# A change to a kernel

A Trainium2 kernel in raw Bass. Each change is traced through the code before it is run; then its result is given, and at the end why.

## The inputs

The reference program's inputs, by name, type and shape:

~~~text
x: float32 [128, 64, 512]
adj: float32 [64, 64]
L0_gnn_weight: float32 [512, 512]
L0_gnn_bias: float32 [512]
L1_gnn_Wq: float32 [512, 512]
L1_gnn_Wk: float32 [512, 512]
L1_gnn_Wv: float32 [512, 512]
L2_gnn_w_qkv: float32 [512, 1536]
L2_gnn_w_proj: float32 [512, 512]
L2_gnn_b_proj: float32 [512]
L2_gnn_ln_gamma: float32 [512]
L2_gnn_ln_beta: float32 [512]
L3_gnn_Wq: float32 [512, 512]
L3_gnn_bq: float32 [512]
L3_gnn_Wk: float32 [512, 512]
L3_gnn_bk: float32 [512]
L3_gnn_Wv: float32 [512, 512]
L3_gnn_bv: float32 [512]
~~~

## The kernel

This version passes the check below. Parts that the changes do not touch are left out, as marked.

~~~python
from contextlib import ExitStack
import concourse.bass as bass
from concourse import mybir
F32, F16 = mybir.dt.float32, mybir.dt.float16
ALU = mybir.AluOpType
ACT = mybir.ActivationFunctionType
AX = mybir.AxisListType
P = 128
LN_EPS = 1e-5
WS = 16.0
PS = 64.0
TINY = 1e-30
def counts(value):
    return not isinstance(value, int) or value > 0
def gnn_kernel(nc, x, adj, w0, b0, wq1, wk1, wv1, wqkv2, wp2, bp2, gam2, bet2,
               wq3, bq3, wk3, bk3, wv3, bv3, out):
    G, N, D = x.shape
    H = 8
    HD = D // H
    NT = 4
    NC = D // P
    ROWS = NT * P
    GROUPS = G * N // ROWS
    B2 = P // N
    NJ = H // 2
    assert N == HD == 64 and D == 512 and B2 == 2 and NC == NT == 4
    SCALE = HD ** -0.5
    x_rows = x.rearrange("g n d -> (g n) d")
    y_rows = out.rearrange("g n d -> (g n) d")
    with ExitStack() as ctx:
        def sb(name, shape, dt):
            return ctx.enter_context(nc.sbuf_tensor(name, shape, dt))
        def bank(name):
            return ctx.enter_context(nc.psum_tensor(name, [P, D], F32))
        def sem(name):
            return ctx.enter_context(nc.semaphore(name))
# ... lines 37 to 46 left out
        ht_a_hi, ht_a_lo = (sb(f"ht_a_{s}", [P, NC, ROWS], F16) for s in ("hi", "lo"))
# ... lines 48 to 67 left out
        NL = 5
# ... lines 69 to 82 left out
        NB, NPJ, NW, NS = 26, 28, 24, 8
        NB_HI, NP_HI, NW_HI = 16, 24, 20
        J_ADJ, J_PROJ0, J_T1, J_M1 = 0, 4, 8, 12
        J_REL, J_SSQ, J_V1, J_OUT1 = 17, 19, (16, 18, 20, 21), 22
        J_Q = {2: 0, 3: 16}
        J_K = {2: 4, 3: 20}
        J_V = {2: 8, 3: 24}
        J_PR2 = 12
        HI_Q, HI_K, HI_V = {2: 0, 3: 12}, {2: 4, 3: 16}, {2: 8, 3: 20}
        PV_ORDER = [("pt", 0), ("pt", 1), ("pv", 0), ("pt", 2), ("pv", 1), ("pt", 3), ("pv", 2), ("pv", 3)]
        J_PT, J_PV = ([PV_ORDER.index((what, t)) for t in range(NT)] for what in ("pt", "pv"))
        J_S = {2: 0, 3: 4}
        def is_group(g, number):
            return isinstance(g, int) and g == number
        def w_turned(L, g):
            if L == 3:
                return NW * g + 12
            return 0 if is_group(g, 0) else NW * g - 8
        def w_attended(L, g):
            return NW * g + (4 if L == 2 else 16 if is_group(g, GROUPS - 1) else 20)
        def w_turned_hi(L, g):
            if L == 3:
                return NW_HI * g + 12
            return 0 if is_group(g, 0) else NW_HI * g - 4
        def w_attended_hi(L, g):
            return NW_HI * g + (4 if L == 2 else 16 if is_group(g, GROUPS - 1) else 20)
# ... lines 109 to 116 left out
        b_done, b_hi, b_lo = sem("b_done"), sem("b_hi"), sem("b_lo")
        p_done, p_hi, p_lo = sem("p_done"), sem("p_hi"), sem("p_lo")
        w_done, w_hi_s, w_lo_s = sem("w_done"), sem("w_hi_s"), sem("w_lo_s")
        s_done, s_read = sem("s_done"), sem("s_read")
# ... lines 121 to 148 left out
        CONVERSIONS = len(converted) + 2 * NC
# ... lines 150 to 153 left out
        def _(sp):
            for b in range(B2):
                sp.dma_start(adj_row[b * N:(b + 1) * N, :], adj).then_inc(adj_in, 16)
            def load_rows(g):
                for t in range(NT):
                    if counts(NB * (g - 1) + J_OUT1 + t + 1):
                        sp.wait_ge(b_lo, NB * (g - 1) + J_OUT1 + t + 1)
                    sp.dma_start(x_in[:, t, :], x_rows[bass.ds(g * ROWS + t * P, P), :]).then_inc(x_loaded[t], 16)
            def store_rows(g):
                for t in range(NT):
                    sp.wait_ge(w_lo_s, w_attended(3, g) + J_PV[t] + 1)
                    sp.dma_start(y_rows[bass.ds(g * ROWS + t * P, P), :], x_late[:, t, :]).then_inc(y_stored[t], 16)
# ... lines 166 to 191 left out
        def _(pe):
            def passes(dst, pairs, first=True, last=True):
                n = 0
                for lhs, rhs in pairs:
                    for a, b in ((0, 0), (0, 1), (1, 0)):
                        mm = pe.matmul(dst, lhs[a], rhs[b], start=(n == 0),
                                       stop=(n == 3 * len(pairs) - 1))
                        n += 1
                return mm
# ... lines 201 to 204 left out
            def conv_w0():
                pe.wait_ge(conv_lo, 1)
            def multiply_m1(fc):
                if fc == 0:
                    pe.wait_ge(stage_in[1], 16)
                    pe.wait_ge(stage_in[2], 16)
                for ec in range(NC):
                    mm = pe.matmul(prod[fc][:, :], x_late[:, ec, fc * P:(fc + 1) * P], work[:, ec, :],
                                   start=(ec == 0), stop=(ec == NC - 1))
                mm.then_inc(setup_pe, 1)
            def conv_m1():
                pe.wait_ge(conv_lo, C_M1 + NC)
            def turn_v1():
                pe.wait_ge(stage_in[0], 32)
                pe.wait_ge(conv_lo, C_M1 + 2)
                for dc in range(NC):
                    for ec in range(NC):
                        mm = pe.transpose(turned[dc][:, ec * P:(ec + 1) * P], x_mid[:, ec, dc * P:(dc + 1) * P],
                                          ident[:, :])
                mm.then_inc(setup_pe, 1)
            def conv_v1():
                pe.wait_ge(conv_lo, C_V1 + NC)
            def set_up_done():
                pe.wait_ge(conv_lo, conv_count["Q3"])
            def conv_all():
                pe.wait_ge(conv_lo, CONVERSIONS)
            def b_bank(g, j):
                if counts(NB * g + j - 1):
                    pe.wait_ge(b_lo, NB * g + j - 1)
                return bank_b[j % 2]
            def adj0(g, t):
                dst = b_bank(g, J_ADJ + t)
                pe.wait_ge(h_ready[0], 4 * g + t + 1)
                for c in range(NC):
                    mm = pe.matmul(dst[:, c * P:(c + 1) * P], h_b[:, t % 2, c * P:(c + 1) * P], adj_norm_t[:, :],
                                   start=(c == 0), stop=(c == NC - 1), skip_group_check=True)
                mm.then_inc(b_done, 1)
            def rows_product(dst, w, ht, t):
                return passes(dst[:, :], [((ht[0][:, c, t * P:(t + 1) * P], ht[1][:, c, t * P:(t + 1) * P]),
                                           (w_hi[w][:, c, :], w_lo[w][:, c, :])) for c in range(NC)])
            def cols_product(dst, w, ht, oc):
                s = slice(oc * P, (oc + 1) * P)
                return passes(dst[:, :], [((w_hi[w][:, c, s], w_lo[w][:, c, s]),
                                           (ht[0][:, c, :], ht[1][:, c, :])) for c in range(NC)])
            HT_B, HT_A = (ht_b_hi, ht_b_lo), (ht_a_hi, ht_a_lo)
            def proj0(g, t):
                dst = b_bank(g, J_PROJ0 + t)
                pe.wait_ge(b_lo, NB * g + J_ADJ + t + 1)
                rows_product(dst, "W0", HT_B, t).then_inc(b_done, 1)
            def turn1(g, t):
                dst = b_bank(g, J_T1 + t)
                pe.wait_ge(h_ready[1], 4 * g + t + 1)
                for c in range(NC):
                    mm = pe.transpose(dst[:, c * P:(c + 1) * P], h_b[:, t % 2, c * P:(c + 1) * P], ident[:, :])
                mm.then_inc(b_done, 1)
            def query1(g, c):
                dst = b_bank(g, J_M1 + c)
                if c == 0:
                    pe.wait_ge(b_lo, NB * g + J_T1 + NT)
                cols_product(dst, "M1", HT_B, c).then_inc(b_done, 1)
            def relation1(g):
                dst = b_bank(g, J_REL)
                pe.wait_ge(b_lo, NB * g + J_M1 + NC)
                n = 0
                for t in range(NT):
                    s = slice(t * P, (t + 1) * P)
                    for c in range(NC):
                        for k, q in ((ht_b_hi, qb_hi), (ht_b_hi, qb_lo), (ht_b_lo, qb_hi)):
                            mm = pe.matmul(dst[:, s], k[:, c, s], q[:, c, s], start=(n == 0),
                                           stop=(n == 3 * NC * NT - 1), skip_group_check=True)
                            n += 1
                mm.then_inc(b_done, 1)
            def square_sum1(g):
                dst = b_bank(g, J_SSQ)
                pe.wait_ge(sq_ready, g + 1)
                for t in range(NT):
                    mm = pe.matmul(dst[:, t:t + 1], rel_sq[:, t, :], ones[:, :], start=(t == 0),
                                   stop=(t == NT - 1), skip_group_check=True)
                mm.then_inc(b_done, 1)
            def value1(g, t):
                rows_product(b_bank(g, J_V1[t]), "V1", HT_B, t).then_inc(b_done, 1)
            def out1(g, t):
                dst = b_bank(g, J_OUT1 + t)
                pe.wait_ge(rello_ready, g + 1)
                pe.wait_ge(b_lo, NB * g + J_V1[t] + 1)
                passes(dst[:, :], [((rel_hi[:, t, :], rel_lo[:, t, :]),
                                    (vb_hi[:, t, :], vb_lo[:, t, :]))]).then_inc(b_done, 1)
            def w_bank(job, t):
                if counts(job - 1):
                    pe.wait_ge(w_lo_s, job - 1)
                return bank_w[t % 2]
            def p_bank(g, j):
                if counts(NPJ * g + j - 1):
                    pe.wait_ge(p_lo, NPJ * g + j - 1)
                return bank_p[j % 2]
            def turn(L, g, t):
                dst = w_bank(w_turned(L, g) + t, t)
                pe.wait_ge(h_ready[L], 4 * g + t + 1)
                for c in range(NC):
                    mm = pe.transpose(dst[:, c * P:(c + 1) * P], h_a[:, t % 2, c * P:(c + 1) * P], ident[:, :])
                mm.then_inc(w_done, 1)
            def query(L, g, c):
                dst = p_bank(g, J_Q[L] + c)
                if c == 0:
                    pe.wait_ge(w_lo_s, w_turned(L, g) + NT)
                cols_product(dst, f"Q{L}", HT_A, c).then_inc(p_done, 1)
            def key(L, g, c):
                cols_product(p_bank(g, J_K[L] + c), f"K{L}", HT_A, c).then_inc(p_done, 1)
            def value(L, g, t):
                rows_product(p_bank(g, J_V[L] + t), f"V{L}", HT_A, t).then_inc(p_done, 1)
            def scores(L, g, t):
                job = NS * g + J_S[L] + t
                if counts(job - 1):
                    pe.wait_ge(s_read, job - 1)
                if t == 0:
                    pe.wait_ge(p_lo, NPJ * g + J_K[L] + NC)
                for j in range(NJ):
                    for b in range(B2):
                        dst = bank_s[t % 2][:, (j * B2 + b) * N:(j * B2 + b + 1) * N]
                        keys = slice(t * P + b * N, t * P + (b + 1) * N)
                        for n, (q, k) in enumerate(((q_hi, k_hi), (q_hi, k_lo), (q_lo, k_hi))):
                            mm = pe.matmul(dst, q[:, j, t * B2 + b, :], k[:, j, keys], start=(j == 0 and b == 0 and n == 0),
                                           stop=(n == 2), skip_group_check=True)
                mm.then_inc(s_done, 1)
            def turn_weights(L, g, t):
                dst = w_bank(w_attended(L, g) + J_PT[t], J_PT[t])
                pe.wait_ge(prob_ready, 8 * g + (4 if L == 3 else 0) + t + 1)
                for j in range(NJ):
                    mm = pe.transpose(dst[:, j * P:(j + 1) * P], work[:, t, j * P:(j + 1) * P], ident[:, :])
                mm.then_inc(w_done, 1)
            def attend(L, g, t):
                dst = w_bank(w_attended(L, g) + J_PV[t], J_PV[t])
                pe.wait_ge(w_lo_s, w_attended(L, g) + J_PT[t] + 1)
                pe.wait_ge(p_lo, NPJ * g + J_V[L] + t + 1)
                for h in range(H):
                    j, r = h // 2, h % 2
                    v = [v_nat[:, t, s, h * HD:(h + 1) * HD] for s in range(2)]
                    p = [pt[:, t % 2, h, :] for pt in (pt_hi, pt_lo)]
                    for n, (sv, sp_) in enumerate(((0, 0), (0, 1), (1, 0))):
                        if L == 2:
                            mm = pe.matmul(dst[r * HD:(r + 1) * HD, j * P:(j + 1) * P], v[sv], p[sp_],
                                           start=(j == 0 and n == 0), stop=(n == 2), skip_group_check=True)
                        else:
                            mm = pe.matmul(dst[:, h * HD:(h + 1) * HD], p[sp_], v[sv],
                                           start=(h == 0 and n == 0), stop=(n == 2), skip_group_check=True)
                mm.then_inc(w_done, 1)
            def project2(g, t):
                dst = p_bank(g, J_PR2 + t)
                pe.wait_ge(w_lo_s, w_attended(2, g) + J_PV[t] + 1)
                rows_product(dst, "P2", HT_A, t).then_inc(p_done, 1)
            def body(gb, ga, gp):
                a, b, p = ga is not None, gb is not None, gp is not None
# ... lines 357 to 375 left out
                if b:
                    proj0(gb, 0)
                if a:
                    scores(2, ga, 0)
                    scores(2, ga, 1)
                    value(2, ga, 0)
                if b:
                    proj0(gb, 1)
                if a:
                    for t in range(2, 4):
                        scores(2, ga, t)
                        value(2, ga, t - 1)
                    value(2, ga, 3)
                    turn_weights(2, ga, 0)
                for t in range(1, 3):
                    if a:
                        turn_weights(2, ga, t)
                    if b:
                        proj0(gb, t + 1)
                    if a:
                        attend(2, ga, t - 1)
                if a:
                    turn_weights(2, ga, 3)
                if b:
                    turn1(gb, 0)
                if a:
                    project2(ga, 0)
                    attend(2, ga, 2)
                if b:
                    turn1(gb, 1)
                if first:
                    multiply_m1(0)
                if a:
                    project2(ga, 1)
                    attend(2, ga, 3)
                if first:
                    multiply_m1(1)
                if b:
                    turn1(gb, 2)
                if a:
                    project2(ga, 2)
                if b:
                    turn1(gb, 3)
                if first:
                    multiply_m1(2)
                    multiply_m1(3)
                if a:
                    project2(ga, 3)
                if first:
                    turn_v1()
                    conv_m1()
                if b:
                    for t in range(3):
                        query1(gb, t)
                if a:
                    turn(3, ga, 0)
                if b:
                    query1(gb, 3)
                if a:
                    turn(3, ga, 1)
                if first:
                    conv_v1()
                if b:
                    value1(gb, 0)
                if a:
                    turn(3, ga, 2)
                if b:
                    relation1(gb)
                if a:
                    turn(3, ga, 3)
                if b:
                    value1(gb, 1)
                    square_sum1(gb)
                if second:
                    conv_all()
                for t in range(2):
                    if a:
                        query(3, ga, t)
                    if b:
                        value1(gb, t + 2)
                for t in range(2, 4):
                    if a:
                        query(3, ga, t)
                    if b:
                        out1(gb, t - 2)
                for t in range(2):
                    if a:
                        key(3, ga, t)
                    if b:
                        out1(gb, t + 2)
                if a:
                    key(3, ga, 2)
                    key(3, ga, 3)
                    value(3, ga, 0)
                    scores(3, ga, 0)
                for t in range(1, 4):
                    if a:
                        scores(3, ga, t)
                        value(3, ga, t)
                    if b:
                        turn(2, gb, t - 1)
                if b:
                    turn(2, gb, 3)
                if a:
                    turn_weights(3, ga, 0)
                    turn_weights(3, ga, 1)
                if first:
                    set_up_done()
            body(0, None, None)
            body(1, 0, None)
            with pe.Fori(2, GROUPS) as i:
                body(i, i - 1, i - 2)
            body(None, GROUPS - 1, GROUPS - 2)
            body(None, None, GROUPS - 1)
        @block.scalar
        def _(act):
            def hi_weights(name):
                slot = {n: s for n, _, s in loads}[name]
                act.wait_ge(stage_in[slot], 16 * slot_turn[name])
                act.activation(w_hi[name][:, :, :], stage[slot][:, :, :], ACT.Copy, scale=WS).then_inc(conv_hi, 1)
            def conv_w0():
                hi_weights("W0")
            def conv_m1(c):
                act.wait_ge(setup_pe, c + 1)
                act.activation(w_hi["M1"][:, c, :], prod[c][:, :], ACT.Copy, scale=WS).then_inc(conv_hi, 1)
            def conv_v1():
                act.wait_ge(setup_pe, NC + 1)
                for c in range(NC):
                    act.activation(w_hi["V1"][:, c, :], turned[c][:, :], ACT.Copy, scale=WS).then_inc(conv_hi, 1)
            others = iter(converted[1:])
            def conv_next():
                hi_weights(next(others))
            def set_up_done():
                act.wait_ge(setup_v, 11)
                act.wait_ge(blocks_zero, 1)
            def relu(L, src, h, t, g, free_sem, free_at):
                act.wait_ge(nbias_ready[L], 4 * g + t + 1)
                if counts(free_at):
                    act.wait_ge(free_sem, free_at)
                act.activation(h[:, t % 2, :], src[:, t, :], ACT.Relu, bias=nbias[:, L, t:t + 1],
                               scale=rstd[:, L, t:t + 1]).then_inc(h_ready[L], 1)
            def relu0(g, t):
                relu(0, x_in, h_b, t, g, b_done, NB * g + (J_T1 + t + 3 - NB if t < 2 else J_ADJ + t - 1))
            def relu1(g, t):
                relu(1, x_in, h_b, t, g, b_done, NB * g + (J_ADJ + t + 3 if t < 2 else J_T1 + t - 1))
            def relu2(g, t):
                relu(2, x_mid, h_a, t, g, w_done, w_turned(3, g - 1) + t + 3 if t < 2 else w_turned(2, g) + t - 1)
            def relu3(g, t):
                relu(3, x_late, h_a, t, g, w_done, w_turned(2, g) + t + 3 if t < 2 else w_turned(3, g) + t - 1)
            def tile_cols(buf, t):
                return buf[:, :, t * P:(t + 1) * P]
            def chunks(bank):
                return bank[:, :].rearrange("p (c r) -> p c r", c=NC)
            def b_read(g, j, dst, shaped=False, **kw):
                act.wait_ge(b_done, NB * g + j + 1)
                src = bank_b[j % 2]
                act.activation(dst, chunks(src) if shaped else src[:, :], ACT.Copy, **kw).then_inc(b_hi, 1)
            def adj0_hi(g, t):
                b_read(g, J_ADJ + t, tile_cols(ht_b_hi, t), True)
            def turn1_hi(g, t):
                b_read(g, J_T1 + t, tile_cols(ht_b_hi, t), True)
            def query1_hi(g, c):
                b_read(g, J_M1 + c, qb_hi[:, c, :])
            def value1_hi(g, t):
                b_read(g, J_V1[t], vb_hi[:, t, :])
            def relation1_hi(g):
                act.wait_ge(b_lo, NB * g + J_REL + 1)
                act.activation(rel_sq[:, :, :], rel[:, :, :], ACT.Square).then_inc(sq_ready, 1)
                act.activation(rel_hi[:, :, :], rel[:, :, :], ACT.Copy).then_inc(relhi_ready, 1)
            def turn_hi(L, g, t):
                act.wait_ge(w_done, w_turned(L, g) + t + 1)
                act.activation(tile_cols(ht_a_hi, t), chunks(bank_w[t % 2]), ACT.Copy).then_inc(w_hi_s, 1)
            def query_hi(L, g, c):
                j = J_Q[L] + c
                act.wait_ge(p_done, NPJ * g + j + 1)
                for r in range(2):
                    f = slice(r * HD, (r + 1) * HD)
                    dst = q_hi[f, c, :, r * N:(r + 1) * N]
                    src = bank_p[j % 2][f, :].rearrange("p (g q) -> p g q", q=N)
                    if L == 3:
                        cp = act.activation(dst, src, ACT.Identity, bias=bias_q[f, c:c + 1])
                    else:
                        cp = act.activation(dst, src, ACT.Copy)
                cp.then_inc(p_hi, 1)
            def key_hi(L, g, c):
                j = J_K[L] + c
                act.wait_ge(p_done, NPJ * g + j + 1)
                if L == 3:
                    act.activation(k_hi[:, c, :], bank_p[j % 2][:, :], ACT.Identity, bias=bias_k[:, c:c + 1])\
                       .then_inc(p_hi, 1)
                else:
                    act.activation(k_hi[:, c, :], bank_p[j % 2][:, :], ACT.Copy).then_inc(p_hi, 1)
            def value_hi(L, g, t):
                j = J_V[L] + t
                act.wait_ge(p_done, NPJ * g + j + 1)
                act.activation(v_nat[:, t, 0, :], bank_p[j % 2][:, :], ACT.Copy).then_inc(p_hi, 1)
            def exp(L, g, t):
                act.wait_ge(sub_ready[L], 4 * g + t + 1)
                act.activation(work[:, t, :], work[:, t, :], ACT.Exp, scale=SCALE / (WS * WS)).then_inc(exp_ready[L], 1)
            def weights_hi(L, g, t):
                act.wait_ge(w_done, w_attended(L, g) + J_PT[t] + 1)
                for b in range(B2):
                    k = slice(b * N, (b + 1) * N)
                    cp = act.activation(pt_hi[k, t % 2, :, k], bank_w[J_PT[t] % 2][k, :].rearrange("p (h q) -> p h q", h=H),
                                        ACT.Copy, scale=PS)
                cp.then_inc(w_hi_s, 1)
            def attn2_hi(g, t):
                act.wait_ge(w_done, w_attended(2, g) + J_PV[t] + 1)
                act.activation(tile_cols(ht_a_hi, t), chunks(bank_w[J_PV[t] % 2]), ACT.Copy, scale=1.0 / PS).then_inc(w_hi_s, 1)
            def body(gb, ga, gp):
                a, b, p = ga is not None, gb is not None, gp is not None
                first, second = is_group(gb, 0), is_group(ga, 0)
                for t in range(2):
                    if a:
                        query_hi(2, ga, t)
                    if p:
                        weights_hi(3, gp, t + 2)
                for t in range(2):
                    if b:
                        relu0(gb, t)
                    if a:
                        query_hi(2, ga, t + 2)
                if first:
                    conv_w0()
                if a:
                    key_hi(2, ga, 0)
                if b:
                    adj0_hi(gb, 0)
                    relu0(gb, 2)
                if a:
                    key_hi(2, ga, 1)
                if second:
                    conv_next()
                if b:
                    adj0_hi(gb, 1)
                    relu0(gb, 3)
                if second:
                    conv_next()
                for t in range(2, 4):
                    if a:
                        key_hi(2, ga, t)
                    if b:
                        adj0_hi(gb, t)
                for t in range(2):
                    if a:
                        exp(2, ga, t)
                        value_hi(2, ga, t)
                    if b:
                        relu1(gb, t)
                if a:
                    for t in range(2, 4):
                        exp(2, ga, t)
                        value_hi(2, ga, t)
                    weights_hi(2, ga, 0)
                    for t in range(1, 3):
                        weights_hi(2, ga, t)
                        attn2_hi(ga, t - 1)
                    weights_hi(2, ga, 3)
                if b:
                    turn1_hi(gb, 0)
                    relu1(gb, 2)
                if a:
                    attn2_hi(ga, 2)
                if b:
                    turn1_hi(gb, 1)
                    relu1(gb, 3)
                if first:
                    conv_m1(0)
                if a:
                    attn2_hi(ga, 3)
                if first:
                    conv_m1(1)
                if b:
                    turn1_hi(gb, 2)
                    turn1_hi(gb, 3)
                if first:
                    conv_m1(2)
                    conv_m1(3)
                    conv_v1()
                if b:
                    query1_hi(gb, 0)
                if a:
                    relu3(ga, 0)
                if b:
                    query1_hi(gb, 1)
                if first:
                    conv_next()
                if a:
                    relu3(ga, 1)
                if b:
                    query1_hi(gb, 2)
                if first:
                    conv_next()
                if a:
                    turn_hi(3, ga, 0)
                    relu3(ga, 2)
                if b:
                    query1_hi(gb, 3)
                if a:
                    turn_hi(3, ga, 1)
                    relu3(ga, 3)
                if b:
                    value1_hi(gb, 0)
                if first:
                    conv_next()
                if a:
                    turn_hi(3, ga, 2)
                if b:
                    relation1_hi(gb)
                if a:
                    turn_hi(3, ga, 3)
                if b:
                    value1_hi(gb, 1)
                if first:
                    conv_next()
                if a:
                    query_hi(3, ga, 0)
                if b:
                    value1_hi(gb, 2)
                if first:
                    conv_next()
                if a:
                    query_hi(3, ga, 1)
                if b:
                    value1_hi(gb, 3)
                if a:
                    query_hi(3, ga, 2)
                    query_hi(3, ga, 3)
                for t in range(2):
                    if a:
                        key_hi(3, ga, t)
                    if b:
                        relu2(gb, t)
                if a:
                    key_hi(3, ga, 2)
                    key_hi(3, ga, 3)
                    value_hi(3, ga, 0)
                for t in range(2):
                    if a:
                        exp(3, ga, t)
                        value_hi(3, ga, t + 1)
                    if b:
                        turn_hi(2, gb, t)
                        relu2(gb, t + 2)
                if a:
                    exp(3, ga, 2)
                    value_hi(3, ga, 3)
                if b:
                    turn_hi(2, gb, 2)
                    turn_hi(2, gb, 3)
                if a:
                    exp(3, ga, 3)
                    weights_hi(3, ga, 0)
                    weights_hi(3, ga, 1)
                if first:
                    set_up_done()
            body(0, None, None)
            body(1, 0, None)
            with act.Fori(2, GROUPS) as i:
                body(i, i - 1, i - 2)
            body(None, GROUPS - 1, GROUPS - 2)
            body(None, None, GROUPS - 1)
        @block.vector
        def _(dve):
            dve.wait_ge(adj_in, 16 * B2)
            dve.tensor_reduce(deg[:, 0:1], adj_row[:, :], AX.X, ALU.add).then_inc(setup_v, 1)
            dve.wait_ge(const_ready, 1)
            for b in range(B2):
                dve.tensor_copy(adj_bd[b * N:(b + 1) * N, b * N:(b + 1) * N], adj_row[b * N:(b + 1) * N, :])\
                   .then_inc(setup_v, 1)
            dve.wait_ge(setup_v, 3)
            dve.tensor_scalar(deg[:, 1:2], deg[:, 0:1], TINY, None, ALU.max).then_inc(setup_v, 1)
            dve.tensor_scalar(deg[:, 2:3], deg[:, 0:1], 0.0, None, ALU.is_gt).then_inc(setup_v, 1)
            dve.wait_ge(setup_v, 5)
            dve.wait_ge(setup_p, 1)
            dve.tensor_scalar(adj_sc[:, :], adj_bd[:, :], deg[:, 3:4], deg[:, 2:3], ALU.mult, ALU.mult)\
               .then_inc(setup_v, 1)
            dve.wait_ge(adjt_done, 1)
            dve.tensor_scalar(adj_norm_t[:, :], bank_w[0][:, 0:P], deg[:, 3:4], deg[:, 2:3], ALU.mult, ALU.mult)\
               .then_inc(setup_v, 1)
            dve.tensor_scalar(mask2[:, :], adj_row[:, :], 0.0, -3e38, ALU.is_equal, ALU.mult).then_inc(setup_v, 1)
            dve.tensor_scalar(mask3[:, :], adj_row[:, :], 0.0, -1e9 / SCALE * WS * WS, ALU.is_equal, ALU.mult)\
               .then_inc(setup_v, 1)
            slots = {n: s for n, _, s in loads}
            def lo_weights(n, dst, src, hi):
                dve.wait_ge(conv_hi, n)
                dve.scalar_tensor_tensor(out=dst, in0=src, scalar=WS, in1=hi, op0=ALU.mult, op1=ALU.subtract)\
                   .then_inc(conv_lo, 1)
            def lo_flat(name):
                lo_weights(conv_count[name], w_lo[name][:, :, :], stage[slots[name]][:, :, :], w_hi[name][:, :, :])
            def conv_w0():
                lo_flat("W0")
            def conv_m1(c):
                lo_weights(C_M1 + c + 1, w_lo["M1"][:, c, :], prod[c][:, :], w_hi["M1"][:, c, :])
            def conv_v1():
                for c in range(NC):
                    lo_weights(C_V1 + c + 1, w_lo["V1"][:, c, :], turned[c][:, :], w_hi["V1"][:, c, :])
            others = iter(converted[1:])
            def conv_next():
                lo_flat(next(others))
            def set_up_done():
                dve.wait_ge(col_in, 32)
                dve.tensor_scalar(bias_q[:, :], bias_q[:, :], WS, None, ALU.mult).then_inc(setup_v, 1)
                dve.tensor_scalar(bias_k[:, :], bias_k[:, :], WS, None, ALU.mult).then_inc(setup_v, 1)
                dve.wait_ge(setup_v, 11)
                dve.wait_ge(small_in, 16 * 4)
                dve.wait_ge(blocks_zero, 1)
            def stats(L, src, g, t):
                dve.bn_stats(bn6[:, L, t, :], src[:, t, :]).then_inc(stats_done[L], 1)
                dve.wait_ge(stats_done[L], 4 * g + t + 1)
                dve.sem_inc(passed_v, 1)
                dve.bn_aggr(mean_var[:, L, t, :], bn6[:, L, t, :]).then_inc(mv_ready[L], 1)
            def tile_cols(buf, t):
                return buf[:, :, t * P:(t + 1) * P]
            def chunks(bank):
                return bank[:, :].rearrange("p (c r) -> p c r", c=NC)
            def lo(dst, src, hi, sem_, scale=None):
                if scale is None:
                    dve.tensor_tensor(dst, src, hi, ALU.subtract).then_inc(sem_, 1)
                else:
                    dve.scalar_tensor_tensor(out=dst, in0=src, scalar=scale, in1=hi, op0=ALU.mult,
                                             op1=ALU.subtract).then_inc(sem_, 1)
            def norm0(g, t):
                dve.wait_ge(x_loaded[t], 16 * g + 16)
                stats(0, x_in, g, t)
            def adj0_lo(g, t):
                dve.wait_ge(b_hi, NB_HI * g + t + 1)
                lo(tile_cols(ht_b_lo, t), chunks(bank_b[(J_ADJ + t) % 2]), tile_cols(ht_b_hi, t), b_lo)
            def residual0(g, t):
                dve.wait_ge(b_done, NB * g + J_PROJ0 + t + 1)
                dve.wait_ge(xb0_ready, 4 * g + t + 1)
                dve.scalar_tensor_tensor(out=x_in[:, t, :], in0=bank_b[(J_PROJ0 + t) % 2][:, :], scalar=1.0 / WS,
                                         in1=x_in[:, t, :], op0=ALU.mult, op1=ALU.add).then_inc(b_lo, 1)
                dve.wait_ge(b_lo, NB * g + J_PROJ0 + t + 1)
                stats(1, x_in, g, t)
            def turn1_lo(g, t):
                dve.wait_ge(b_hi, NB_HI * g + 4 + t + 1)
                lo(tile_cols(ht_b_lo, t), chunks(bank_b[(J_T1 + t) % 2]), tile_cols(ht_b_hi, t), b_lo)
            def query1_lo(g, c):
                dve.wait_ge(b_hi, NB_HI * g + 8 + c + 1)
                lo(qb_lo[:, c, :], bank_b[(J_M1 + c) % 2][:, :], qb_hi[:, c, :], b_lo)
            def value1_lo(g, t):
                dve.wait_ge(b_hi, NB_HI * g + 12 + t + 1)
                lo(vb_lo[:, t, :], bank_b[J_V1[t] % 2][:, :], vb_hi[:, t, :], b_lo)
            def relation1(g):
                dve.wait_ge(b_done, NB * g + J_REL + 1)
                dve.scalar_tensor_tensor(out=rel[:, :, :], in0=chunks(bank_b[J_REL % 2]), scalar=1.0 / (WS * WS),
                                         in1=adj_bd[:, :].unsqueeze(1).broadcast_to((P, NT, P)),
                                         op0=ALU.mult, op1=ALU.mult).then_inc(b_lo, 1)
            def relation1_lo(g):
                dve.wait_ge(relhi_ready, g + 1)
                dve.tensor_tensor(rel_lo[:, :, :], rel[:, :, :], rel_hi[:, :, :], ALU.subtract)\
                   .then_inc(rello_ready, 1)
            def ssq1(g):
                dve.wait_ge(b_done, NB * g + J_SSQ + 1)
                dve.tensor_scalar(rel_ssq[:, :], bank_b[J_SSQ % 2][:, 0:NT], WS * WS, None, ALU.mult)\
                   .then_inc(b_lo, 1)
            def residual1(g, t):
                dve.wait_ge(b_done, NB * g + J_OUT1 + t + 1)
                dve.wait_ge(rn_ready, g + 1)
                if counts(4 * g - 3 + t):
                    dve.wait_ge(xo_ready, 4 * g - 3 + t)
                dve.scalar_tensor_tensor(out=x_mid[:, t, :], in0=bank_b[(J_OUT1 + t) % 2][:, :],
                                         scalar=rel_rn[:, t:t + 1], in1=x_in[:, t, :], op0=ALU.mult, op1=ALU.add)\
                   .then_inc(b_lo, 1)
                dve.wait_ge(b_lo, NB * g + J_OUT1 + t + 1)
                stats(2, x_mid, g, t)
            def turn_lo(L, g, t):
                dve.wait_ge(w_hi_s, w_turned_hi(L, g) + t + 1)
                lo(tile_cols(ht_a_lo, t), chunks(bank_w[t % 2]), tile_cols(ht_a_hi, t), w_lo_s)
# ... lines 846 to 858 left out
            def key_lo(L, g, c):
                j = J_K[L] + c
                dve.wait_ge(p_hi, NP_HI * g + HI_K[L] + c + 1)
                if L == 3:
                    dve.scalar_tensor_tensor(out=k_lo[:, c, :], in0=bank_p[j % 2][:, :], scalar=bias_k[:, c:c + 1],
                                             in1=k_hi[:, c, :], op0=ALU.add, op1=ALU.subtract).then_inc(p_lo, 1)
                else:
                    lo(k_lo[:, c, :], bank_p[j % 2][:, :], k_hi[:, c, :], p_lo)
            def value_lo(L, g, t):
                j = J_V[L] + t
                dve.wait_ge(p_hi, NP_HI * g + HI_V[L] + t + 1)
                lo(v_nat[:, t, 1, :], bank_p[j % 2][:, :], v_nat[:, t, 0, :], p_lo)
            def per_head(buf, t):
                return buf[:, t, :].rearrange("p (h k) -> p h k", h=H)
            def scores(L, g, t):
                mask = mask2 if L == 2 else mask3
                dve.wait_ge(s_done, NS * g + J_S[L] + t + 1)
                dve.tensor_tensor(per_head(work, t), bank_s[t % 2][:, :].rearrange("p (h k) -> p h k", h=H),
                                  mask[:, :].unsqueeze(1).broadcast_to((P, H, N)), ALU.add).then_inc(s_read, 1)
            def softmax_max(L, g, t):
                dve.wait_ge(s_read, NS * g + J_S[L] + t + 1)
                dve.tensor_reduce(row_max[:, t, :], per_head(work, t), AX.X, ALU.max).then_inc(max_ready[L], 1)
            def softmax_sum(L, g, t):
                dve.wait_ge(exp_ready[L], 4 * g + t + 1)
                dve.tensor_reduce(row_sum[:, t, :], per_head(work, t), AX.X, ALU.add).then_inc(sum_ready[L], 1)
                dve.wait_ge(sum_ready[L], 4 * g + t + 1)
                dve.reciprocal(row_inv[:, t, :], row_sum[:, t, :]).then_inc(inv_ready[L], 1)
            def weights_lo(L, g, t):
                dve.wait_ge(w_hi_s, w_attended_hi(L, g) + (J_PT[t] if L == 2 else t) + 1)
                for b in range(B2):
                    k = slice(b * N, (b + 1) * N)
                    sub = dve.scalar_tensor_tensor(out=pt_lo[k, t % 2, :, k], scalar=PS, in1=pt_hi[k, t % 2, :, k],
                                                   in0=bank_w[J_PT[t] % 2][k, :].rearrange("p (h q) -> p h q", h=H),
                                                   op0=ALU.mult, op1=ALU.subtract)
                sub.then_inc(w_lo_s, 1)
            def attn2_lo(g, t):
                dve.wait_ge(w_hi_s, w_attended_hi(2, g) + J_PV[t] + 1)
                lo(tile_cols(ht_a_lo, t), chunks(bank_w[J_PV[t] % 2]), tile_cols(ht_a_hi, t), w_lo_s, 1.0 / PS)
            def project2(g, t):
                j = J_PR2 + t
                dve.wait_ge(p_done, NPJ * g + j + 1)
                dve.scalar_tensor_tensor(out=work[:, t, :], in0=bank_p[j % 2][:, :], scalar=1.0 / (WS * WS),
                                         in1=biasp[:, :], op0=ALU.mult, op1=ALU.add).then_inc(p_lo, 1)
                dve.wait_ge(p_lo, NPJ * g + j + 1)
                stats(4, work, g, t)
            def residual2(g, t):
                dve.wait_ge(xo_ready, 4 * g + t + 1)
                dve.wait_ge(mv_ready[4], 4 * g + t + 1)
                dve.scalar_tensor_tensor(out=work[:, t, :], in0=work[:, t, :], scalar=mean_var[:, 4, t, 0:1],
                                         in1=gamma[:, :], op0=ALU.subtract, op1=ALU.mult).then_inc(og_ready, 1)
                dve.wait_ge(og_ready, 4 * g + t + 1)
                dve.wait_ge(rstd_ready[4], 4 * g + t + 1)
                dve.scalar_tensor_tensor(out=x_late[:, t, :], in0=work[:, t, :], scalar=rstd[:, 4, t:t + 1],
                                         in1=x_late[:, t, :], op0=ALU.mult, op1=ALU.add).then_inc(x3_ready, 1)
                dve.wait_ge(x3_ready, 4 * g + t + 1)
                stats(3, x_late, g, t)
            def result(g, t):
                job = w_attended(3, g) + J_PV[t] + 1
                dve.wait_ge(w_done, job)
                dve.wait_ge(xb3_ready, 4 * g + t + 1)
                dve.scalar_tensor_tensor(out=x_late[:, t, :], in0=bank_w[J_PV[t] % 2][:, :], scalar=1.0 / (WS * PS),
                                         in1=x_late[:, t, :], op0=ALU.mult, op1=ALU.add).then_inc(w_lo_s, 1)
            def body(gb, ga, gp):
# ... lines 922 to 962 left out
                if a:
                    for t in range(2):
                        scores(2, ga, t)
                        softmax_max(2, ga, t)
                    value_lo(2, ga, 0)
                    softmax_sum(2, ga, 0)
                if b:
                    residual0(gb, 1)
                if a:
                    for t in range(2, 4):
                        scores(2, ga, t)
                        softmax_max(2, ga, t)
                        softmax_sum(2, ga, t - 1)
                        value_lo(2, ga, t - 1)
                    softmax_sum(2, ga, 3)
                    value_lo(2, ga, 3)
                    weights_lo(2, ga, 0)
                    weights_lo(2, ga, 1)
# ... lines 981 to 996 left out
                    project2(ga, 1)
                    attn2_lo(ga, 3)
                if first:
                    conv_m1(1)
                if b:
                    turn1_lo(gb, 2)
                if a:
                    residual2(ga, 0)
                if b:
                    turn1_lo(gb, 3)
                if first:
                    conv_m1(2)
                    conv_m1(3)
                    conv_v1()
                if a:
                    project2(ga, 2)
                    project2(ga, 3)
                if b:
                    query1_lo(gb, 0)
                if a:
                    residual2(ga, 1)
                if b:
                    query1_lo(gb, 1)
                if first:
                    conv_next()
                if a:
                    residual2(ga, 2)
                if b:
                    query1_lo(gb, 2)
                if first:
                    conv_next()
                if a:
                    turn_lo(3, ga, 0)
                    residual2(ga, 3)
                if b:
                    query1_lo(gb, 3)
                if a:
                    turn_lo(3, ga, 1)
                if b:
                    value1_lo(gb, 0)
                if first:
                    conv_next()
                if a:
                    turn_lo(3, ga, 2)
                if b:
                    relation1(gb)
                if a:
                    turn_lo(3, ga, 3)
                if b:
                    relation1_lo(gb)
                    value1_lo(gb, 1)
                    ssq1(gb)
                if first:
                    conv_next()
                if a:
                    query_lo(3, ga, 0)
                if b:
                    value1_lo(gb, 2)
                if first:
                    conv_next()
                if a:
                    query_lo(3, ga, 1)
                if b:
                    value1_lo(gb, 3)
                for t in range(2, 4):
                    if a:
                        query_lo(3, ga, t)
                    if b:
                        residual1(gb, t - 2)
                for t in range(2):
                    if a:
                        key_lo(3, ga, t)
                    if b:
                        residual1(gb, t + 2)
                if a:
                    key_lo(3, ga, 2)
                    key_lo(3, ga, 3)
                    value_lo(3, ga, 0)
                    for t in range(2):
                        scores(3, ga, t)
                        softmax_max(3, ga, t)
                    softmax_sum(3, ga, 0)
                    value_lo(3, ga, 1)
                if b:
                    turn_lo(2, gb, 0)
                if a:
                    scores(3, ga, 2)
                    softmax_max(3, ga, 2)
                    softmax_sum(3, ga, 1)
                    value_lo(3, ga, 2)
                if b:
                    turn_lo(2, gb, 1)
                if a:
                    scores(3, ga, 3)
                    softmax_max(3, ga, 3)
                    softmax_sum(3, ga, 2)
                    value_lo(3, ga, 3)
                if b:
                    turn_lo(2, gb, 2)
                    turn_lo(2, gb, 3)
                if a:
                    softmax_sum(3, ga, 3)
                    weights_lo(3, ga, 0)
                    weights_lo(3, ga, 1)
                if first:
                    set_up_done()
            body(0, None, None)
            body(1, 0, None)
            with dve.Fori(2, GROUPS) as i:
                body(i, i - 1, i - 2)
            body(None, GROUPS - 1, GROUPS - 2)
            body(None, None, GROUPS - 1)
        @block.gpsimd
        def _(pool):
            pool.memset(adj_bd[:, :], 0.0).then_inc(const_ready, 1)
            pool.memset(neg_half[:, :], -0.5).then_inc(zero_ready, 1)
            pool.memset(ident[:, :], 0.0).then_inc(zero_ready, 1)
            pool.memset(ones[:, :], 1.0).then_inc(zero_ready, 1)
            pool.wait_ge(zero_ready, 3)
            pool.affine_select(out=ident[:, :], in_=ident[:, :], compare_op=ALU.not_equal, fill=1.0, base=0,
                               pattern=[[-1, P]], channel_multiplier=1).then_inc(ident_ready, 1)
            pool.wait_ge(setup_v, 4)
            pool.tensor_tensor(deg[:, 3:4], deg[:, 1:2], neg_half[:, :], ALU.pow).then_inc(setup_p, 1)
            def biases_here():
                pool.wait_ge(bias0_in, 16)
            def clear_blocks():
                for blocks in (q_hi, q_lo, pt_hi, pt_lo):
                    zero = pool.memset(blocks[:, :, :, :], 0.0)
                zero.then_inc(blocks_zero, 1)
                pool.wait_ge(small_in, 16 * 4)
            def root(L, g, t, bias=True):
                pool.wait_ge(mv_ready[L], 4 * g + t + 1)
                pool.sem_inc(passed_p, 1)
                pool.tensor_scalar(var_eps[:, L, t:t + 1], mean_var[:, L, t, 1:2], LN_EPS, None, ALU.add)\
                    .then_inc(ve_ready[L], 1)
                pool.wait_ge(ve_ready[L], 4 * g + t + 1)
                pool.tensor_tensor(rstd[:, L, t:t + 1], var_eps[:, L, t:t + 1], neg_half[:, :], ALU.pow)\
                    .then_inc(rstd_ready[L], 1)
                if bias:
                    pool.wait_ge(rstd_ready[L], 4 * g + t + 1)
                    pool.sem_inc(passed_p, 1)
                    pool.tensor_scalar(nbias[:, L, t:t + 1], rstd[:, L, t:t + 1], mean_var[:, L, t, 0:1], -1.0,
                                       ALU.mult, ALU.mult).then_inc(nbias_ready[L], 1)
            def add_rows(dst, a, b, sem_):
                pool.tensor_tensor(dst, a, b, ALU.add).then_inc(sem_, 1)
            def softmax_shift(L, g, t):
                pool.wait_ge(max_ready[L], 4 * g + t + 1)
                heads = work[:, t, :].rearrange("p (h k) -> p h k", h=H)
                pool.tensor_tensor(heads, heads, row_max[:, t, :].unsqueeze(2).broadcast_to((P, H, N)),
                                   ALU.subtract).then_inc(sub_ready[L], 1)
            def normalise(L, g, t):
                pool.wait_ge(inv_ready[L], 4 * g + t + 1)
                heads = work[:, t, :].rearrange("p (h k) -> p h k", h=H)
                pool.tensor_tensor(heads, heads, row_inv[:, t, :].unsqueeze(2).broadcast_to((P, H, N)),
                                   ALU.mult).then_inc(prob_ready, 1)
            def bias_rows0(g, t):
                pool.wait_ge(h_ready[0], 4 * g + t + 1)
                add_rows(x_in[:, t, :], x_in[:, t, :], bias0[:, :], xb0_ready)
            def beta_rows2(g, t):
                pool.wait_ge(b_lo, NB * g + J_OUT1 + t + 1)
                if counts(16 * g):
                    pool.wait_ge(y_stored[t], 16 * g)
                if is_group(g, 0):
                    pool.wait_ge(conv_lo, CONVERSIONS)
                add_rows(x_late[:, t, :], x_mid[:, t, :], beta[:, :], xbeta_ready)
            def output_rows2(g, t):
                pool.wait_ge(p_lo, NPJ * g + J_PR2 + t + 1)
                pool.wait_ge(xbeta_ready, 4 * g + t + 1)
                add_rows(x_late[:, t, :], x_late[:, t, :], work[:, t, :], xo_ready)
            def bias_rows3(g, t):
                pool.wait_ge(h_ready[3], 4 * g + t + 1)
                add_rows(x_late[:, t, :], x_late[:, t, :], biasv[:, :], xb3_ready)
            def norm1(g):
                pool.wait_ge(b_lo, NB * g + J_SSQ + 1)
                pool.tensor_tensor(rel_rn[:, :], rel_ssq[:, :], neg_half[:, :].broadcast_to((P, NT)), ALU.pow)\
                    .then_inc(rn_ready, 1)
            def body(gb, ga, gp):
                a, b, p = ga is not None, gb is not None, gp is not None
                first, second = is_group(gb, 0), is_group(ga, 0)
                if b:
                    for t in range(NT):
                        root(0, gb, t)
                if first:
                    biases_here()
                if b:
                    for t in range(NT):
                        bias_rows0(gb, t)
                if a:
                    for t in range(NT):
                        beta_rows2(ga, t)
                if b:
                    root(1, gb, 0)
                if a:
                    softmax_shift(2, ga, 0)
                    softmax_shift(2, ga, 1)
                    normalise(2, ga, 0)
                if b:
# ... lines 1194 to 1234 left out
_INS = ['x', 'adj', 'L0_gnn_weight', 'L0_gnn_bias', 'L1_gnn_Wq', 'L1_gnn_Wk', 'L1_gnn_Wv', 'L2_gnn_w_qkv',
        'L2_gnn_w_proj', 'L2_gnn_b_proj', 'L2_gnn_ln_gamma', 'L2_gnn_ln_beta', 'L3_gnn_Wq', 'L3_gnn_bq',
        'L3_gnn_Wk', 'L3_gnn_bk', 'L3_gnn_Wv', 'L3_gnn_bv']
_OUTS = [((128, 64, 512), 'float32')]
def kernel(**inputs):
# ... lines 1240 to 1245 left out
    for name in _INS:
        a = _np.ascontiguousarray(inputs[name])
        arrays[f"in_{name}_dram"] = a
        args.append(nc.dram_tensor(f"in_{name}_dram", a.shape, _mybir.dt.from_np(a.dtype), kind="ExternalInput").ap())
    for i, (shape, dtype) in enumerate(_OUTS):
        dt = _mybir.dt.from_np(_np.dtype(dtype))
        args.append(nc.dram_tensor(f"out_{i}_dram", shape, dt, kind="ExternalOutput").ap())
# ... lines 1253 to 1257 left out
~~~

## The check

Each version is built for the chip and then run in the instruction-level simulator with its race detector on. The run must end, and the outputs must be finite and agree with the reference within bounds. A version can fail by a data race, a semaphore race, a deadlock, NaN or inf, wrong values, a read of memory that it has not written, or a refusal by the build. The simulator fills memory that was never written with NaN and refuses most reads of bytes that still belong to an earlier tile.

## Change 1, to the kernel above

~~~diff
--- before.py
+++ after.py
@@ -468,15 +468,19 @@
                     key(3, ga, 3)
                     value(3, ga, 0)
                     scores(3, ga, 0)
-                for t in range(1, 4):
+                for t in range(1, 3):
                     if a:
                         scores(3, ga, t)
                         value(3, ga, t)
                     if b:
                         turn(2, gb, t - 1)
-                if b:
+                if a:
+                    scores(3, ga, 3)
+                if b:
+                    turn(2, gb, 2)
                     turn(2, gb, 3)
                 if a:
+                    value(3, ga, 3)
                     turn_weights(3, ga, 0)
                     turn_weights(3, ga, 1)
                 if first:
@@ -544,6 +548,8 @@
                 act.activation(rel_hi[:, :, :], rel[:, :, :], ACT.Copy).then_inc(relhi_ready, 1)
             def turn_hi(L, g, t):
                 act.wait_ge(w_done, w_turned(L, g) + t + 1)
+                if L == 2 and counts(NPJ * (g - 1) + J_V[3] + t + 1):
+                    act.wait_ge(p_done, NPJ * (g - 1) + J_V[3] + t + 1)
                 act.activation(tile_cols(ht_a_hi, t), chunks(bank_w[t % 2]), ACT.Copy).then_inc(w_hi_s, 1)
             def query_hi(L, g, c):
                 j = J_Q[L] + c
@@ -717,13 +723,14 @@
                     if b:
                         turn_hi(2, gb, t)
                         relu2(gb, t + 2)
+                if b:
+                    turn_hi(2, gb, 2)
                 if a:
                     exp(3, ga, 2)
+                if b:
+                    turn_hi(2, gb, 3)
+                if a:
                     value_hi(3, ga, 3)
-                if b:
-                    turn_hi(2, gb, 2)
-                    turn_hi(2, gb, 3)
-                if a:
                     exp(3, ga, 3)
                     weights_hi(3, ga, 0)
                     weights_hi(3, ga, 1)
@@ -1089,12 +1096,14 @@
                 if a:
                     scores(3, ga, 3)
                     softmax_max(3, ga, 3)
+                if b:
+                    turn_lo(2, gb, 2)
+                if a:
                     softmax_sum(3, ga, 2)
+                if b:
+                    turn_lo(2, gb, 3)
+                if a:
                     value_lo(3, ga, 3)
-                if b:
-                    turn_lo(2, gb, 2)
-                    turn_lo(2, gb, 3)
-                if a:
                     softmax_sum(3, ga, 3)
                     weights_lo(3, ga, 0)
                     weights_lo(3, ga, 1)
~~~

### Trace

1. Hunks in order.
- PE tail: `value(3, ga, 3)` moves from before `turn(2, gb, 2)` to after `turn(2, gb, 3)`. It touches ht_a (read), bank_p, bank_w, p_done and w_done.
- `turn_hi`: for L == 2, a new wait on p_done at `NPJ * (g - 1) + J_V[3] + t + 1`, if that counts.
- ACT tail: the order becomes turn_hi 2, exp 2, turn_hi 3, value_hi 3, exp 3. It touches w_hi_s, p_hi, ht_a_hi.
- DVE tail: the order becomes max 3, turn_lo 2, softmax_sum 2, turn_lo 3, value_lo 3, softmax_sum 3. It touches w_lo_s, p_lo, ht_a_lo.

2. Can ht_a be overwritten while `value(3, ga, 3)` still reads it? `rows_product(..., HT_A, t)` reads columns t*P to t*P+P of ht_a_hi and ht_a_lo, and `turn_hi(2, gb, 3)` writes those columns. Formerly turn 3 followed value 3 on PE, so w_done carried the order. Now turn 3 precedes value 3, so w_done alone no longer does. With gb = 1 the new wait is 28*0 + 24 + 3 + 1 = 28. The p_done increments of group 0 run to value 3, job 27, which makes 28. The wait therefore names exactly value 3's completion; its increment sits on its last matmul, and the Trainium skill's TensorE page has matmuls finish in program order.

3. Earlier readers of the same columns: `query(3)` and `key(3)` read all columns through `ht[0][:, c, :]`. They are jobs 16 to 23, before value 0, so p_done at 25 + t covers them for t = 0..3. For t = 2 the wait is 27, which is value 2, issued before turn 1.

4. Is ht_a_lo guarded too? `turn_lo` has no p_done wait. It waits `w_hi_s, w_turned_hi(L, g) + t + 1`, the increment of the turn_hi activation for the same t, which ACT issues only after its p_done wait. For gb = 1: w_turned_hi = 20 - 4 = 16, so t = 3 needs 20. w_hi_s still rises in the order turn_hi 0..3, weights_hi 0, 1, so 20 is turn_hi 3. Guarded transitively.

5. First and last trips. For gb = 0 the threshold is -28 + 25 + t, that is -3 to 0, so `counts` drops it; no layer-3 value precedes. In the Fori, g = i gives 28*(i-1) + 25 + t, the same form as value_hi's threshold for ga = i-1. In `body(None, GROUPS-1, ...)` no turn(2) exists and the order is scores 3, value 3, as before.

6. Does the new wait make a cycle? turn_hi 3 needs PE's turn 3 and value 3.
- turn 3 has job w_turned + 3, so it needs w_lo_s at w_turned + 2, which is turn_lo 1, and `h_ready[2]` from relu2(gb, 3). ACT issues that relu2 before turn_hi 2; it needs only turn 1 done.
- value 3 is job 27: p_lo at 28g + 26, which is value_lo 1. DVE issues it before turn_lo 0.
- turn_lo 1 follows value_lo 2 and softmax_sum 1, which need value_hi 2 and exp 1, both ahead of turn_hi 2 on ACT.
None of these waits on turn_hi 3.

7. The other crossings. PE's scores 3 is job 8g + 7 and needs s_read at 8g + 6, layer-3 scores 1 on DVE: early. turn 2 needs turn_lo 0 and relu2(gb, 2), which ACT issues after turn_hi 0. DVE's turn_lo 2 needs turn_hi 2, which ACT issues before exp 2; softmax_sum 2 then finds exp 2 coming. turn_lo 3 needs turn_hi 3, which follows exp 2. value_lo 3 and softmax_sum 3 need value_hi 3 and exp 3, which follow. No cycle.

8. Could Pool close one? Its tail order is left out in part. softmax_sum 2 already needed exp 2, behind relu2 3 and so behind root(2, gb, 3). What it newly waits on, turn_hi 2, needs relu2 2, turn 2 and value 2, all met earlier. softmax_shift 2 and 3 follow max 2 and max 3, which stay ahead of the moved lines. No new Pool edge appears.

9. Are banks and counters still matched? turn 2 writes bank_w[0] after turn_lo 0; turn 3 writes bank_w[1] after turn_lo 1; turn_weights 0 is job 24g + 20 and needs w_lo_s 24g + 19, turn_lo 2. Value 3 writes bank_p[1] after value_lo 1, the last reader of job 25. p_hi, p_lo, w_lo_s each keep their job order. v_nat tile 3 is still written before attend's p_lo wait. p_done has only PE incrementing it, in order, so the new wait is unambiguous.

10. Forecast: no fault found. The riskiest access is turn_hi(2, gb, 3) overwriting ht_a_hi ahead of value(3, ga, 3); it is closed by `act.wait_ge(p_done, NPJ * (g - 1) + J_V[3] + t + 1)`, with turn_lo covered through w_hi_s. A pass is expected.

Verdict before the run: it passes the check (chance of passing: 94 in 100).

### Result

The version passed the check.

## Why change 1 passed

A near version failed with a data race:

~~~text
RaceCondition: Single-core race (core 0)
WRITE(ht_a_hi) without proper synchronization with prior op READ(ht_a_hi) which is PE instruction #1191, but this WRITE is only synchronized with PE instructions through #1189.
Prior Instruction I-1589 :  PE Matmult out=[dt.float32@bank_p1_set:[[512, 128], [1, 512]]] in=[dt.float16@V3_lo_set:[[2048, 128], [1, 512]], dt.float16@ht_a_hi_set+384:[[2048, 128], [1, 128]]] start_tensor_calc=False stop_tensor_calc=False tile_size=(128, 128) tile_position=(0, 0) 
[cut]
~~~

From that version to this one:

~~~diff
--- before.py
+++ after.py
@@ -549,5 +549,5 @@
             def turn_hi(L, g, t):
                 act.wait_ge(w_done, w_turned(L, g) + t + 1)
-                if L == 2 and counts(NPJ * (g - 1)):
+                if L == 2 and counts(NPJ * (g - 1) + J_V[3] + t + 1):
                     act.wait_ge(p_done, NPJ * (g - 1) + J_V[3] + t + 1)
                 act.activation(tile_cols(ht_a_hi, t), chunks(bank_w[t % 2]), ACT.Copy).then_inc(w_hi_s, 1)
~~~

The easiest place to break is `turn_hi(2, gb, 3)`. PE now issues `turn(2, gb, 3)` before `value(3, ga, 3)`, so the wait on w_done no longer covers value 3's reads of ht_a_hi columns 384 to 511. The line that covers them is `act.wait_ge(p_done, NPJ * (g - 1) + J_V[3] + t + 1)`. For gb = 1 and t = 3 it asks for 0 + 24 + 3 + 1 = 28, the increment on value 3's last matmul. `turn_lo` takes the same order through w_hi_s.

The near version has that wait, but guards it with `counts(NPJ * (g - 1))`. At g = 1 this is `counts(0)`, false, so `body(1, 0, None)` loses the wait; in the Fori g is no int and the wait stays. The message fits: a PE read of `ht_a_hi_set+384` (t = 3) with `V3_lo_set` into `bank_p1_set` (job 27, odd) lies past #1189. The write it does not name is likely turn_hi(2, 1, 3), and #1189 likely the last transpose of turn 3. The passing guard tests the threshold itself: 25 to 28 at g = 1, and -3 to 0 at g = 0, where no layer-3 value has run.

The rule, from the code and the message: where a compute instruction overwrites what another engine reads, with no barrier between, a wait must cover the last reader on that engine, and its guard must drop it only where no such reader exists or another wait already covers it.

On a chip. No chip run of this version is shown, and a pass in the simulator leaves that open.

The trace in hindsight. The forecast was right. Step 2 decided it: it put gb = 1 into the new wait and got 28, exactly the trip on which the near version fails. Step 4 carried the cover on to ht_a_lo, and step 5 showed that the guard drops the wait only for gb = 0.

Step 6 is false in "it needs only turn 1 done": `relu` also waits `nbias_ready[L], 4 * g + t + 1`, which is 8 for gb = 1, t = 3. Step 8 brings in that root, so the no-cycle finding stands.

Step 8 rested in part on Pool's left-out tail. The result settles that doubt for the simulator: the run ended with no deadlock.

To carry over. When a reader is moved behind the instruction whose semaphore used to cover it, check that the added wait names the completion of the reader or of a later compute instruction on its engine, and evaluate its guard with numbers on the first trip that has a reader, here g = 1, where a guard on `NPJ * (g - 1)` gives 0.
